# Buffer-reuse waits for the sync engine's loads of attention output tiles into the second layer norm and its transposes

A Trainium2 kernel in raw Bass, reviewed for correctness before it was run.

## The reference

~~~python
import numpy as np
import jax
import jax.numpy as jnp
def _softmax(x, axis=-1):
    return jax.nn.softmax(x, axis=axis)
def _gelu(x):
    return jax.nn.gelu(x, approximate=True)
def _silu(x):
    return jax.nn.silu(x)
def _sigmoid(x):
    return jax.nn.sigmoid(x)
def _layernorm(x, axis=-1, eps=1e-05):
    m = jnp.mean(x, axis=axis, keepdims=True)
    v = jnp.var(x, axis=axis, keepdims=True)
    return (x - m) / jnp.sqrt(v + eps)
def _scatter_add(tgt, idx, src, axis=0):
    return tgt.at[idx].add(src)
def _segment_sum(src, seg, n):
    return jax.ops.segment_sum(src, seg, n)
kernel_name = 'mk_seq_preln_d1_jaxref_r4_43890f'
def setup_inputs(seed: int=0):
    np.random.seed(seed)
    _w = jnp.asarray
    def _L0_attn_setup():
        import jax, jax.numpy as jnp
        import numpy as np
        HEADS = 32
        key = jax.random.key(seed)
        ks = jax.random.split(key, 5)
        H = 1024
        B, S = (2, 512)
        w_scale = 1.0 / np.sqrt(H)
        return {'x': jax.random.normal(ks[0], (B, S, H), dtype=jnp.float32), 'attn_qkvw': jax.random.normal(ks[1], (H, 3 * H), dtype=jnp.float32) * w_scale, 'attn_qkvb': jax.random.normal(ks[2], (3 * H,), dtype=jnp.float32) * 0.02, 'attn_ow': jax.random.normal(ks[3], (H, H), dtype=jnp.float32) * w_scale, 'attn_ob': jax.random.normal(ks[4], (H,), dtype=jnp.float32) * 0.02}
    _L0_attn_in = _L0_attn_setup()
    def _L0_ffn_setup():
        import jax, jax.numpy as jnp
        import numpy as np
        D = 1024
        F = 2752
        B, S = (4, 512)
        key = jax.random.key(seed)
        k_x, k_g, k_u, k_d = jax.random.split(key, 4)
        scale = 0.02
        return {'x': jax.random.normal(k_x, (B, S, D), dtype=jnp.float32), 'W_gate': jax.random.normal(k_g, (F, D), dtype=jnp.float32) * scale, 'W_up': jax.random.normal(k_u, (F, D), dtype=jnp.float32) * scale, 'W_down': jax.random.normal(k_d, (D, F), dtype=jnp.float32) * scale}
    _L0_ffn_in = _L0_ffn_setup()
    _d = {'L0_attn_x': _L0_attn_in['x'], 'L0_attn_attn_qkvw': _L0_attn_in['attn_qkvw'], 'L0_attn_attn_qkvb': _L0_attn_in['attn_qkvb'], 'L0_attn_attn_ow': _L0_attn_in['attn_ow'], 'L0_attn_attn_ob': _L0_attn_in['attn_ob'], 'L0_ffn_W_gate': _L0_ffn_in['W_gate'], 'L0_ffn_W_up': _L0_ffn_in['W_up'], 'L0_ffn_W_down': _L0_ffn_in['W_down']}
    _x0 = _d['L0_attn_x']
    _d['L0_attn_x'] = jax.random.normal(jax.random.fold_in(jax.random.key(seed), 1), (2, 1024, 1024), dtype=_x0.dtype)
    del _x0
    return _d
def reference(L0_attn_x, L0_attn_attn_qkvw, L0_attn_attn_qkvb, L0_attn_attn_ow, L0_attn_attn_ob, L0_ffn_W_gate, L0_ffn_W_up, L0_ffn_W_down):
    def _L0_attn_ref(x, attn_qkvw, attn_qkvb, attn_ow, attn_ob):
        import jax, jax.numpy as jnp
        import numpy as np
        HEADS = 32
        B, S, H = x.shape
        hd = H // HEADS
        scale = 1.0 / np.sqrt(hd)
        qkv = x @ attn_qkvw + attn_qkvb
        qkv = qkv.reshape(B, S, 3, HEADS, hd)
        q = jnp.transpose(qkv[:, :, 0], (0, 2, 1, 3))
        k = jnp.transpose(qkv[:, :, 1], (0, 2, 1, 3))
        v = jnp.transpose(qkv[:, :, 2], (0, 2, 1, 3))
        scores = jnp.einsum('bhqd,bhkd->bhqk', q, k) * scale
        probs = jax.nn.softmax(scores, axis=-1)
        ctx = jnp.einsum('bhqk,bhkd->bhqd', probs, v)
        ctx = jnp.transpose(ctx, (0, 2, 1, 3)).reshape(B, S, H)
        return ctx @ attn_ow + attn_ob
    def _L0_ffn_ref(x, W_gate, W_up, W_down):
        import jax, jax.numpy as jnp
        import numpy as np
        D = 1024
        F = 2752
        B, S = (4, 512)
        out_shape = x.shape[:-1] + (W_down.shape[0],)
        xt = x.reshape(-1, x.shape[-1])
        up = xt @ W_up.T
        gate = jax.nn.silu(xt @ W_gate.T)
        y = gate * up @ W_down.T
        return y.reshape(out_shape)
    x = L0_attn_x
    x = x + _L0_attn_ref(_layernorm(x, axis=-1), L0_attn_attn_qkvw, L0_attn_attn_qkvb, L0_attn_attn_ow, L0_attn_attn_ob)
    x = x + _L0_ffn_ref(_layernorm(x, axis=-1), L0_ffn_W_gate, L0_ffn_W_up, L0_ffn_W_down)
    return x
_drawn_inputs = setup_inputs
def setup_inputs(seed=0):
    import zlib
    import numpy as np
    out = dict(_drawn_inputs(seed))
    spreads = {}
    factors = {'L0_attn_attn_qkvb': 2.756, 'L0_attn_attn_ob': 2.815}
    for name, (base, spread) in spreads.items():
        noise = np.random.default_rng([zlib.crc32(name.encode()), seed]).standard_normal(out[name].shape)
        drawn = base * np.exp(spread * noise) if base else spread * noise
        out[name] = jnp.asarray(drawn.astype(out[name].dtype))
    for name, factor in factors.items():
        out[name] = (out[name] * factor).astype(out[name].dtype)
    return out
~~~

## The kernel before

This version deadlocked:

~~~text
DeadlockException: Deadlock detected!
simulate(): machine quiescent with 28 timeline(s) still parked — deadlock:
  core 0 I-11759: parked on DeviceAcquire { device: Engine { engine: PE, component: WAIT_STAGE }, role: OTHER, parts: DeviceParts { mask: 65535, mode: 0 } }
  core 0 I-11759: parked on SemWait { wait: SyncWait { sync_type: semaphore, id: 111, ant_name: Some("v_n"), wait_mode: sem_ge_imm, wait_value: Some(18), wait_reg: None }, receive_overhead_ns: 29 }
  core 0 I-11760: parked on DeviceAcquire { device: Engine { engine: PE, component: WAIT_STAGE }, role: OTHER, parts: DeviceParts { mask: 65535, mode: 0 } }
  core 0 I-11761: parked on DeviceAcquire { device: Engine { engine: PE, component: WAIT_STAGE }, role: OTHER, parts: DeviceParts { mask: 65535, mode: 0 } }
  core 0 I-11762: parked on DeviceAcquire { device: Engine { engine: PE, component: WAIT_STAGE }, role: OTHER, parts: DeviceParts { mask: 65535, mode: 0 } }
  core 0 I-11763: parked on DeviceAcquire { device: Engine { engine: PE, component: WAIT_STAGE }, role: OTHER, parts: DeviceParts { mask: 65535, mode: 0 } }
  core 0 I-11764: parked on DeviceAcquire { device: Engine { engine: PE, component: WAIT_STAGE }, role: OTHER, parts: DeviceParts { mask: 65535, mode: 0 } }
  core 0 I-11765: parked on DeviceAcquire { device: Engine { engine: PE, component: WAIT_STAGE }, role: OTHER, parts: DeviceParts { mask: 65535, mode: 0 } }
[cut]
~~~

Parts that the change does not touch are left out, as marked.

~~~python
import concourse.bass as bass
from concourse import mybir
from contextlib import ExitStack
B, S, H, HEADS, HD, F = 2, 1024, 1024, 32, 32, 2752
P = 128
KT = H // P
TT = S // P
NF = (F + P - 1) // P
FL = F - (NF - 1) * P
GH = 8
NG = HEADS // GH
ALL = B * HEADS
VW = 66
NPU = 5
LAG = 3
LEAD = 48
PACE = 3
AHEAD = 11
EPS = 1e-5
SCALE = HD ** -0.5
POOL_PL = (1, 4, 7, 10, 13)
NU = NF - 1
CH = NF // 2
AHEAD_G = 5
RING = 7
NW = 3 * NG
FIRST = [(0,), (1,), (2, 3), (4, 5), (6, 7)]
PLACE = [(0, 1, 2, 3, 4, 5, 6), (1, 2, 4, 0, 3, 6, 5)]
def schedule():
# ... lines 30 to 55 left out
    follow["ohi"] = lambda i, n: [(2, ("olo", i, n))]
    follow["olo"] = lambda i, n: ([(1, ("oload", i + 2))] if i < 2 and n == 3 else []) + ([(3, ("oready", i // 2))] if i % 2 and n == 3 else [])
    follow["cin"] = lambda c, half: [(14 if c < B * KT - 1 else 7, ("cdiv", c, half))]
    follow["cdiv"] = lambda c, half: [(5 if c < B * KT - 1 else 4, ("ch", c, half))]
# ... lines 60 to 92 left out
    def bank(rest=1):
        while len(groups) >= 2 and clock[0] < made.get(groups[-2], clock[0]) + rest:
            yield None
    def past(g):
        while g >= 2 and ("ctx", GH * (g - 1) - 1, TT - 1, 1) not in made:
            yield None
    def v_group(g):
# ... lines 100 to 113 left out
    def qk_chunk(c, what):
        i = 3 * (c // 2) + 1 + what
        loaded(i)
        until("wlo", i, 3)
        if c == B * KT - 1 and what == 1:
            defer(1, "oload", 0)
            defer(2, "oload", 1)
            defer(4, "ctload", 0)
            defer(6, "boload")
            for n in range(2):
                defer(8 + 2 * n, "xrload", n)
                defer(18 + 2 * n, "xbo", n)
        if c == KT - 1 and what == 0:
            for t in range(3):
                defer(2 + 3 * t, "nload", 1, t)
        for half in range(2):
            if c == KT - 1 and what == 1 and half == 1:
                yield from turned(0)
                yield from turned(1)
                defer(5, "nload", 1, 3)
            if c == B * KT - 1 and what == 1 and half == 1:
                for i in range(2):
                    for n in range(4):
                        defer(2 + 5 * i + n + n // 2, "ohi", i, n)
            yield from bank()
            for k in range(KT):
# ... lines 140 to 143 left out
                yield 3
        if c % 2 and not (c == KT - 1 and what == 1):
            loaded(i + 2)
    def turned(t):
# ... lines 148 to 169 left out
    def project(b):
# ... lines 171 to 176 left out
        for t in range(TT):
            n = TT * b + t
            for half in range(2):
# ... lines 180 to 182 left out
                for k in range(KT):
# ... lines 184 to 187 left out
                    yield 3
                if half == 0 and 3 <= n + 2 < B * TT:
                    while n + 2 == TT and ("cst", B * KT - 1, 1) not in made:
                        yield None
                    while n and ("ystore", n - 1) not in made:
                        yield None
                    defer(2, "ctload", n + 2)
# ... lines 195 to 246 left out
    def scores(j, t, half):
        step("a", j, t, half)
        if t == TT - 1 and half == 1:
            step("mm", j)
            defer(2, "mrow", j)
# ... lines 252 to 314 left out
    def context(j, t, half):
        if t == 0 and half == 0:
            while ("v", j // GH, TT - 1, KT - 1) not in made:
                more()
# ... lines 319 to 331 left out
    for u in range(last):
        j, t, half = u // 16, u // 2 % TT, u % 2
        if u % 16 == 0:
            load_stack(j + 2)
        if u % 8 == 4 and u < 64:
            step("sload", u // 8)
            defer(4, "sstat", u // 8)
        if u == 66:
            step("rstd", 1)
        if sums and u % 4 == 2:
            c = sums.pop(0)
            inverse(c)
            parts += [(u + 9, c, 0), (u + 40, c, 1)]
        if parts and u >= parts[0][0]:
            _, c, h = parts.pop(0)
            until("rst", c)
# ... lines 348 to 382 left out
def feed_forward(step):
# ... lines 384 to 410 left out
    for i, (u, q) in enumerate(order):
        want = needs[min(i + AHEAD_G, len(order) - 1)]
        for v in (want[0] - 1, want[0]):
            for r in range(operands(v) if v >= 0 else 0):
                if (v, r) <= want and (v, r) not in split:
                    if r == 0 and v:
                        step("gs", v)
                    split.add((v, r))
                    step("gsp", v, r)
                    if r == operands(v) - 1 and v + 2 < hidden:
                        step("gin", v + 2)
        step("g", u, q)
# ... lines 423 to 444 left out
    for v in range(visits):
# ... lines 446 to 456 left out
        for c in range(2):
            step("y", v, c)
            if c == 0 and v:
                if v + 1 < visits:
                    step("hsp", 2 * v + 2)
# ... lines 462 to 477 left out
def of_part(c, half):
    return 2 * c + half + 1
def of_tr(n, t, g):
    return (n * TT + t) * 2 + g + 1
def of_norm(n, t):
# ... lines 483 to 507 left out
def on_pool(n):
    return n % 16 in POOL_PL and n // 16 < ALL - 1
def pool_lows(n):
    heads = min(n // 16, ALL - 1)
# ... lines 512 to 519 left out
SEMS = ["d_const", "d_w", "g_wh", "v_wl", "p_tr", "a_xh", "v_xl", "v_st", "v_var", "a_sd", "v_rq", "v_n", "d_s", "v_ss",
# ... lines 521 to 527 left out
def program(nc, x, wqkv, bqkv, wo, bo, wgu, wt, wd, ident, out):
    f32, f32r = mybir.dt.float32, mybir.dt.float32r
    ALU, ACT, AX = mybir.AluOpType, mybir.ActivationFunctionType, mybir.AxisListType
    ctx = ExitStack()
    with ctx:
        s = {name: ctx.enter_context(nc.semaphore(name)) for name in SEMS}
        ps = [ctx.enter_context(nc.psum_tensor(f"ps{i}", [P, 512], f32)) for i in range(8)]
        def sb(name, shape, dt=f32):
            return ctx.enter_context(nc.sbuf_tensor(name, shape, dt))
# ... lines 537 to 595 left out
        def internal(name, shape):
            return nc.dram_tensor(name, shape, f32, kind="Internal").ap()
# ... lines 598 to 641 left out
        def pe_program(e):
# ... lines 643 to 649 left out
            for what, *at_ in plan:
                if what == "tr":
                    n, t, g = at_
                    if n == 1:
                        bk = ps[6 + groups % 2]
                        pe.wait_ge(*freed[groups % 2])
                        freed[groups % 2] = ("v_xl", of_tr(n, t, g))
                        groups += 1
                        src = turn[n][t]
                    elif n == 0:
                        bk = ps[2 * (t % 2) + g]
                        src = ln_n[t % 4]
                        if t >= 2:
                            pe.wait_ge("v_xl", of_tr(n, t - 2, g))
                    else:
                        bk, src = tr_bank(n, t, g), turn[n][t]
# ... lines 666 to 677 left out
                    for k in range(4):
                        i = e.transpose(bk[:, P * k:P * k + P], src[:, P * (4 * g + k):P * (4 * g + k) + P], idt[:, :])
                    i.then_inc(s["p_tr"], 1)
                elif what == "v":
                    g, t, k = at_
                    if k == 0:
# ... lines 684 to 687 left out
                        freed[nb] = ("v_vl", of_v(g, t))
                        pe.wait_ge("v_xl", of_tr(g // NG, t if g % NG == 0 else TT - 1, 1))
                    z, w = tile_of(t), 3 * g % 2
                    i = product3(ps[6 + nb][:, 0:256], xh[:, k, z], xl[:, k, z], wh[:, w, k, :], wl[:, w, k, :], k, k == KT - 1)
                    if k == KT - 1:
                        i.then_inc(s["p_v"], 1)
                elif what == "qk":
                    c, kind, half, k = at_
                    u = 3 * (c // 2) + 1 + kind
                    if k == 0:
                        nb = groups % 2
                        groups += 1
                        pe.wait_ge("v_wl", of_split(u))
                        pe.wait_ge("v_xl", of_tr(c // KT, TT - 1, 1))
                        pe.wait_ge(*freed[nb])
                        freed[nb] = ("v_ql", of_qk(c, kind, half))
# ... lines 704 to 783 left out
                elif what == "y":
                    v, c = at_
                    banks = [ps[4 + 2 * (v % 2) + half] for half in range(2)]
                    if c == 0 and v >= 2:
                        pe.wait_ge("v_y", 2 * (v - 1))
                    elif c == 0:
# ... lines 790 to 808 left out
        def act_program(e):
            act = Line(e, s)
            for what, *at_ in plan:
# ... lines 812 to 820 left out
                elif what == "trh":
# ... lines 822 to 826 left out
                    else:
                        bk = ps[2 * (t % 2) + g]
                    act.wait_ge("p_tr", of_tr(n, t, g))
                    e.activation(xh[:, 4 * g:4 * g + 4, tile_of(t)], bk[:, :].rearrange("p (k c) -> p k c", k=4), ACT.Copy).then_inc(s["a_xh"], 1)
                elif what == "vh":
# ... lines 832 to 835 left out
                    else:
                        act.wait_ge("p_tr", of_tr(0, TT - 1, 1) if g else 0)
                    src = ps[6 + bank_of["v", g, t]][:, 0:256].rearrange("p (h d) -> p h d", d=HD)
                    e.activation(vt[g % 2][:, t, :, 0:HD], src, ACT.Copy).then_inc(s["a_vh"], 1)
                elif what == "qh":
# ... lines 841 to 844 left out
                    act.wait_ge("d_const", 32)
                    act.wait_ge("p_tr", of_tr(c // KT, TT - 1, 1))
                    act.wait_ge(f"d_stg{sl}", 32 * ((n - 1) // 2))
                    bias = bqkv_c[:, KT * kind + c % KT:KT * kind + c % KT + 1]
# ... lines 849 to 878 left out
                elif what == "e":
                    n, i = at_
                    act.wait_ge("d_bs", 16 * (4 * (n - 2) + i))
                    for q, m, g in ((0, 0, 0), (5, 0, 1), (2, 1, 0), (6, 1, 1)):
                        act.wait_ge("p_tr", of_tr(n, 2 * i + m, g))
                        src = tr_bank(n, m, g)[:, :].rearrange("p (k c) -> p k c", k=4)
                        e.activation(eb[:, q, :, :], src, ACT.Copy).then_inc(s["a_e"], 1)
# ... lines 886 to 896 left out
                elif what == "gsp":
                    u, q = at_
                    n = of_operand(u, q) - 1
                    act.wait_ge(f"d_g{u % 2}", 16 * (u // 2 + 1))
                    if u % NF < NU and q in (1, 2, 3, 6):
                        act.wait_ge("g_s", of_weights(u, {1: 2, 2: 1, 3: 0, 6: 3}[q]))
                    act.wait_ge("p_g", ring_free(n))
# ... lines 904 to 946 left out
        def dve_program(e):
# ... lines 948 to 964 left out
            for what, *at_ in plan:
                if what == "norm":
# ... lines 967 to 980 left out
                    for t in tiles:
                        dve.wait_ge("p_tr", of_tr(0, t - 4, 1) if t >= 4 else 0)
                        e.tensor_scalar(ln_n[t % 4][:, :], ln_x[t % 4][:, :], mv[:, 0, t, 0:1], rq[:, 0, t:t + 1],
                                        ALU.subtract, ALU.mult).then_inc(s["v_n"], 1)
# ... lines 985 to 1012 left out
                elif what == "trl":
                    n, t, g = at_
                    bk = ps[6 + bank_of["tr", n, t, g]] if n == 1 else ps[2 * (t % 2) + g]
                    dve.wait_ge("a_xh", of_tr(n, t, g))
                    z, k = tile_of(t), slice(4 * g, 4 * g + 4)
                    e.tensor_tensor(xl[:, k, z], bk[:, :].rearrange("p (k c) -> p k c", k=4), xh[:, k, z], ALU.subtract).then_inc(s["v_xl"], 1)
# ... lines 1019 to 1037 left out
                elif what == "ones":
                    dve.wait_ge("p_tr", of_tr(0, TT - 1, 1))
                    for i in range(3):
                        e.memset(kst[i][96:98, :].bitcast(f32), -1.0).then_inc(s["v_one"], 1)
# ... lines 1042 to 1088 left out
                elif what == "e":
# ... lines 1090 to 1092 left out
                    dve.wait_ge("d_bs", 16 * (4 * (n - 2) + i))
                    dve.wait_ge("p_tr", of_tr(n, 2 * i + 1, 1))
                    dve.wait_ge("a_e", first + 3)
                    e.tensor_tensor(eb[:, 3, :, :], b12, eb[:, 0, :, :], ALU.subtract).then_inc(s["v_e"], 1)
                    e.tensor_tensor(eb[:, 2, :, :], b22, eb[:, 2, :, :], ALU.subtract).then_inc(s["v_e"], 1)
                    dve.wait_ge("v_e", first + 1)
                    e.tensor_tensor(eb[:, 1, :, :], b22, eb[:, 3, :, :], ALU.subtract).then_inc(s["v_e"], 1)
                    dve.wait_ge("v_e", first + 3)
                    e.scalar_tensor_tensor(eb[:, 4, :, :], b21, -1.0, eb[:, 1, :, :], ALU.mult, ALU.add).then_inc(s["v_e"], 1)
                elif what == "bsp":
                    b, m = at_
                    q, n = PLACE[b][m], 7 * b + m
                    for i in range(2):
                        z = slice(2 * i, 2 * i + 2)
                        dve.wait_ge("a_bh", of_block(b, m) - 1 + i)
                        e.tensor_tensor(bl[q][:, z, :], braw[n % 2][:, z, :], bh[q][:, z, :], ALU.subtract).then_inc(s["v_bl"], 1)
                elif what == "gsp":
                    u, q = at_
                    n = of_operand(u, q) - 1
                    dve.wait_ge("a_gh", n + 1)
                    e.tensor_tensor(gl[n % RING][:, :, :], gu_operand(u, q), gh[n % RING][:, :, :], ALU.subtract).then_inc(s["v_gl"], 1)
                elif what == "g":
                    u, q = at_
                    if q == 0:
                        continue
                    n = of_product(u, q)
                    bk = ps[(n - 1) % 4]
                    dve.wait_ge("p_g", n)
                    if u % NF == NU:
                        dve.wait_ge("a_x", u + 1)
                        if q == 1:
                            dve.wait_ge("v_h", of_hidden(u - 1, 1))
                        to = (gu, gx)[q - 1]
                        e.tensor_tensor(to[:, :], bk[:, :], gx[:, :], ALU.add).then_inc(s["v_po"], 1)
                    elif q == 1:
                        dve.wait_ge("a_x", u + 1)
                        dve.wait_ge("v_h", of_hidden(u - 1, 1) if u else 0)
                        e.tensor_tensor(gu[:, :], bk[:, :], gx[:, :], ALU.add).then_inc(s["v_po"], 1)
                    elif q == 2:
                        dve.wait_ge("v_po", of_sum(u, 0))
                        if u:
                            dve.wait_ge("d_hs0", 16 * u)
                        else:
                            dve.wait_ge("d_ys1", 16 * 5)
                        e.tensor_tensor(gy[:, :], bk[:, :], gu[:, :], ALU.add).then_inc(s["v_po"], 1)
                    elif q == 3:
                        dve.wait_ge("d_hs1", 16 * u)
                        dve.wait_ge("v_po", of_sum(u, 1))
                        e.tensor_tensor(gz[:, :], bk[:, :], gy[:, :], ALU.add).then_inc(s["v_po"], 1)
                        e.tensor_tensor(gu[:, :], bk[:, :], gu[:, :], ALU.add).then_inc(s["v_po"], 1)
                    elif q == 4:
                        dve.wait_ge("v_po", of_sum(u, 2))
                        e.scalar_tensor_tensor(gy[:, :], bk[:, :], -1.0, gy[:, :], ALU.mult, ALU.add).then_inc(s["v_po"], 1)
                    elif q == 5:
                        e.tensor_tensor(gx[:, :], bk[:, :], gx[:, :], ALU.add).then_inc(s["v_po"], 1)
                    else:
                        dve.wait_ge("v_po", of_sum(u, 3))
                        e.tensor_tensor(gu[:, :], bk[:, :], gu[:, :], ALU.add).then_inc(s["v_po"], 1)
                elif what == "mul":
                    u, half = at_
                    w = slice(0 if u % NF < NU else P - FL, P)
                    gate, up = (gx, gu)[half], (gy, gz)[half]
                    dve.wait_ge("a_sl", of_hidden(u, half))
                    if u % NF < NU:
                        dve.wait_ge("v_po", of_sum(u, 4 if half == 0 else 2))
                    e.tensor_tensor(up[w, :], up[w, :], gate[w, :], ALU.mult).then_inc(s["v_h"], 1)
                elif what == "dsp":
                    f, = at_
                    dve.wait_ge("a_dh", f + 1)
                    if f == NF - 1:
                        for i in range(2):
                            dve.wait_ge(f"d_hs{i}", 16 * B * NF)
                    e.tensor_tensor(dl[f][:, :], draw[draw_of(f)][:, :], dh[f][:, :], ALU.subtract).then_inc(s["v_dl"], 1)
                elif what == "hsp":
                    m, = at_
                    c = m % 2
                    dve.wait_ge("p_y", m - 1)
                    if c == 0:
                        dve.wait_ge("a_hh", of_parts(m))
                        e.tensor_tensor(hl[c][:, :, :], hraw[c][:, :, :], hh[c][:, :, :], ALU.subtract).then_inc(s["v_hl"], 1)
                    else:
                        i = CH - 1
                        dve.wait_ge("a_hh", of_parts(m))
                        e.tensor_tensor(hh[c][FL:P, i, :], hraw[c][FL:P, i, :], hl[c][FL:P, i, :], ALU.subtract).then_inc(s["v_hs"], 1)
                        e.tensor_tensor(hl[c][:, 0:i, :], hraw[c][:, 0:i, :], hh[c][:, 0:i, :], ALU.subtract).then_inc(s["v_hl"], 1)
                elif what == "yadd":
                    v, = at_
                    for half in range(2):
                        dve.wait_ge("p_y", of_y(v, half if v == B * TT - 1 else 1))
                        dve.wait_ge(f"d_yi{half}", 16 * (v + 1))
                        bk = ps[4 + 2 * (v % 2) + half]
                        e.tensor_tensor(yb[half][:, :], bk[:, :], yb[half][:, :], ALU.add).then_inc(s["v_y"], 1)
        def pool_program(e):
            pool = Line(e, s)
            for what, *at_ in plan:
                if what == "whi":
                    i, n = at_
                    sl, z = i % 2, slice(2 * n, 2 * n + 2)
                    pool.wait_ge("d_w", 16 * (i + 1))
                    if i >= 2:
                        g, kind = divmod(i - 2, 3)
                        if kind == 0:
                            pool.wait_ge("p_v", of_v(g, TT - 1))
                        else:
                            pool.wait_ge("p_qk", of_qk(2 * g + 1, kind - 1, 1))
                    e.tensor_scalar(wh[:, sl, z], wraw[:, z, :], 1.0, 0.0, ALU.mult, ALU.add).then_inc(s["g_wh"], 1)
                elif what == "pl":
                    j, t, half = at_
                    n = of_tile(j, t, half)
                    sl = (n - 1) % NPU
                    if on_pool(n - 1):
                        pool.wait_ge("a_ph", n)
                        e.tensor_tensor(pl[sl][:, :], pu[sl][:, :], ph[sl][:, :], ALU.subtract).then_inc(s["g_pl"], 1)
                elif what == "cdiv":
                    c, half = at_
                    n = of_part(c, half)
                    i = int(n == 2 * B * KT)
                    pool.wait_ge(f"d_c{i}", 96 if i else 96 * n)
                    e.tensor_tensor(ca[i][:, :], ca[i][:, :], cb[i][:, :], ALU.add).then_inc(s["g_cs"], 1)
                    pool.wait_ge("g_cs", 2 * n - 1)
                    e.tensor_tensor(ca[i][:, :], ca[i][:, :], cr[i][:, :], ALU.mult).then_inc(s["g_cs"], 1)
                elif what == "xbo":
                    n, = at_
                    pool.wait_ge(f"d_xr{n % 3}", 16 * (n // 3 + 1))
                    pool.wait_ge("d_bo", 16)
                    e.tensor_tensor(xr[n % 3][:, :], xr[n % 3][:, :], bo_b[:, :], ALU.add).then_inc(s["g_xr"], 1)
                elif what == "gs":
                    u, = at_
                    if u % NF < NU:
                        (a11, a12), (a21, a22) = ([graw[u % 2][:, kind, 4 * k:4 * k + 4, :] for k in range(2)] for kind in range(2))
                        s0, s1 = (gs[u % 2][n][:, :, :] for n in range(2))
                        pool.wait_ge(f"d_g{u % 2}", 16 * (u // 2 + 1))
                        if u >= 2:
                            pool.wait_ge("v_gl", of_operand(u - 2, operands(u - 2) - 1))
                        else:
                            pool.wait_ge("g_xr", B * TT)
                            pool.wait_ge("d_cs", 32 * of_part(B * KT - 1, 1))
                        e.tensor_tensor(s0, a21, a22, ALU.add).then_inc(s["g_s"], 1)
                        pool.wait_ge("g_s", of_weights(u, 0))
                        e.tensor_tensor(a21, a11, a21, ALU.subtract).then_inc(s["g_s"], 1)
                        e.tensor_tensor(s1, s0, a11, ALU.subtract).then_inc(s["g_s"], 1)
                        pool.wait_ge("g_s", of_weights(u, 2))
                        pool.wait_ge("v_gl", of_operand(u, 1))
                        e.tensor_tensor(s1, a12, s1, ALU.subtract).then_inc(s["g_s"], 1)
        def sp_program(e):
            sp = Line(e, s)
            def copy(dst, src, name):
                dst, src = (a.bitcast(f32) if a.dtype == f32r else a for a in (dst, src))
                e.dma_start(dst, src).then_inc(s[name], 16)
            for what, *at_ in plan:
                if what == "xload":
                    t, = at_
                    sp.wait_ge("v_n", of_norm(0, t - 4) if t >= 4 else 0)
                    copy(ln_x[t % 4][:, :], x[0, tile_of(t), :], f"d_x{t % 4}")
                    if t == 1:
                        copy(idt[:, :], ident, "d_const")
                        copy(bqkv_c[:, :], bqkv, "d_const")
                elif what == "sload":
                    t, = at_
                    sp.wait_ge("v_ss", t)
                    copy(ln_s[:, :], x[1, tile_of(t), :], "d_s")
                elif what == "nload":
                    n, t = at_
                    if n == 1:
                        if t in (3, 4):
                            sp.wait_ge(f"d_stg{t - 3}", 32 * (of_qk(KT - 1, 1, 1) // 2))
                        elif t > 4:
                            sp.wait_ge("p_tr", of_tr(1, t - 5, 1))
                        src = x[1, tile_of(t), :]
                    else:
                        if n == 2 and t == 0:
                            sp.wait_ge("d_cs", 32 * of_part(B * KT - 1, 1))
                            sp.wait_ge("p_st", of_tile(ALL - 1, TT - 1, 1))
                            sp.wait_ge("p_a", of_tile(ALL - 1, TT - 1, 1))
                        elif t < 2:
                            sp.wait_ge("p_tr", of_tr(2, TT - 2 + t, 1))
                        else:
                            sp.wait_ge("p_tr", of_tr(n, t - 2, 1))
                        r = tile_at(t) + TT * (n - 2)
                        if n == 2:
                            sp.wait_ge(f"d_ys{r % 3}", 16 * (r // 3 + 1))
                        else:
                            for i in range(3):
                                sp.wait_ge(f"d_ys{i}", 16 * len(range(i, B * TT, 3)))
                        src = y_d[n - 2, tile_of(tile_at(t)), :]
                    copy(turn[n][t][:, :], src, f"d_n{t}")
                elif what == "wload":
                    i, = at_
                    sp.wait_ge("v_wl", of_split(i - 1) if i else 0)
                    g, kind = divmod(i % NW, 3)
                    copy(wraw[:, :, :], wqkv[(2, 0, 1)[kind], g], "d_w")
                elif what == "qkst":
                    c, kind, half = at_
                    n = of_qk(c, kind, half)
                    sl = (n - 1) % 2
                    sp.wait_ge("v_ql", n)
                    for part in range(2):
                        copy((q_d, k_d)[kind][part, tile_of(c), halves(half)], stg[sl][:, part, :], f"d_stg{sl}")
                elif what == "stack":
                    j, = at_
                    m = of_qk(j // 4, 1, 1)
                    sp.wait_ge("d_stg0", 32 * (m // 2))
                    sp.wait_ge("d_stg1", 32 * (m // 2))
                    sp.wait_ge("p_st", of_tile(j - 3, TT - 1, 1) if j >= 3 else 0)
                    rows = slice(HD * j, HD * j + HD)
                    for r, (qp, kp) in enumerate(((0, 0), (0, 1), (1, 0))):
                        copy(qst[j % 3][HD * r:HD * r + HD, :], q_d[qp, rows, :], f"d_st{j % 3}")
                        copy(kst[j % 3][HD * r:HD * r + HD, :], k_d[kp, rows, :], f"d_st{j % 3}")
                elif what == "mst":
                    j, = at_
                    sp.wait_ge("v_ml", j + 1)
                    copy(qst[j % 3][96:97, :], mh[:, j % 2, :], f"d_m{j % 2}")
                    copy(qst[j % 3][97:98, :], ml[:, j % 2, :], f"d_m{j % 2}")
                elif what == "ust":
                    j, = at_
                    sp.wait_ge("a_u", 2 * (j + 1))
                    copy(c_d[0, HD * j:HD * j + HD, :], uu[j % 2][0:HD, :], f"d_u{j % 2}")
                    copy(c_d[1, HD * j:HD * j + HD, :], uu[j % 2][HD:2 * HD, :], f"d_u{j % 2}")
                    copy(z_d[j:j + 1, :], uu[j % 2][64:65, :], f"d_u{j % 2}")
                elif what == "zin":
                    c, = at_
                    for i in range(2):
                        sp.wait_ge(f"d_u{i}", 48 * (4 * c + 4) // 2)
                    sp.wait_ge(f"d_r{c % 2}", 16 * (c // 2))
                    copy(zt[c % 2][:, :], z_d[4 * c:4 * c + 4, :].rearrange("h (a n) -> (h a) n", n=HD), f"d_z{c % 2}")
                elif what == "rst":
                    c, = at_
                    sp.wait_ge("v_r", c + 1)
                    copy(r_d[4 * c:4 * c + 4, :].rearrange("h (a n) -> (h a) n", n=HD), zt[c % 2][:, :], f"d_r{c % 2}")
                elif what == "cin":
                    c, half = at_
                    n = of_part(c, half)
                    i, z, q = int(n == 2 * B * KT), tile_of(c), halves(half)
                    sp.wait_ge(f"d_r{c % 2}", 16 * (c // 2 + 1))
                    if i:
                        sp.wait_ge("p_pv", of_tile(ALL - 1, TT - 1, 1))
                    else:
                        sp.wait_ge("d_cs", 32 * (n - 1))
                        sp.wait_ge("v_ss", TT)
                    copy(ca[i][:, :], c_d[0, z, q], f"d_c{i}")
                    copy(cb[i][:, :], c_d[1, z, q], f"d_c{i}")
                    for h in range(4):
                        copy(cr[i][HD * h:HD * h + HD, :], r_d[4 * c + h, q].partition_broadcast(HD), f"d_c{i}")
                elif what == "cst":
                    c, half = at_
                    n = of_part(c, half)
                    i, z, q = int(n == 2 * B * KT), tile_of(c), halves(half)
                    sp.wait_ge("v_cl", n)
                    copy(n_d[0, z, q], ch[i][:, :], "d_cs")
                    copy(n_d[1, z, q], cl[i][:, :], "d_cs")
                elif what == "oload":
                    i, = at_
                    if i == 0:
                        sp.wait_ge("v_wl", of_split(B * NW - 1))
                    elif i == 1:
                        sp.wait_ge("p_qk", of_qk(B * KT - 1, 0, 1))
                    else:
                        sp.wait_ge("v_ol", 4 * (i - 1))
                    copy(oraw[i % 2][:, :, :], wo[i], f"d_o{i % 2}")
                elif what == "boload":
                    sp.wait_ge("p_tr", of_tr(1, TT - 1, 1))
                    copy(bo_b[:, :], bo.partition_broadcast(P), "d_bo")
                elif what == "ctload":
                    n, = at_
                    b, t = divmod(n, TT)
                    if n < 3:
                        sp.wait_ge("p_qk", of_qk(B * KT - 1, int(n > 0), 1))
                        sp.wait_ge("p_v", of_v(B * NG - 1, TT - 1))
                    else:
                        sp.wait_ge("p_o", of_o(n - 3, 1))
                    sp.wait_ge("d_cs", 32 * of_part(KT * b + KT - 1, 1))
                    for part in range(2):
                        src = n_d[part, H * b:H * b + H, tile_of(t)].rearrange("(k p) c -> p k c", p=P)
                        copy(ct[n % 3][:, part, :, :], src, f"d_ct{n % 3}")
                elif what == "xrload":
                    n, = at_
                    b, t = divmod(n, TT)
                    if n >= 3:
                        sp.wait_ge(f"d_ys{n % 3}", 16 * (n // 3))
                        sp.wait_ge("v_os", n - 2)
                    elif n == 2:
                        for i in range(2):
                            sp.wait_ge(f"d_stg{i}", 32 * (of_qk(B * KT - 1, 1, 1) // 2))
                    else:
                        sp.wait_ge("p_tr", of_tr(1, TT - 1, 1))
                    copy(xr[n % 3][:, :], x[b, tile_of(t), :], f"d_xr{n % 3}")
                elif what == "ystore":
                    n, = at_
                    b, t = divmod(n, TT)
                    sp.wait_ge("v_o", of_o(n, 1))
                    copy(y_d[b, tile_of(t), :], xr[n % 3][:, :], f"d_ys{n % 3}")
                elif what == "bst":
                    n, i = at_
                    sp.wait_ge("a_e", of_pair(n, i))
                    sp.wait_ge("v_e", of_pair(n, i))
                    copy(b_d[n - 2, :, :, :, tile_of(i)], eb[:, :, :, :], "d_bs")
                elif what == "bload":
                    b, m = at_
                    n = 7 * b + m
                    sp.wait_ge("d_bs", 16 * 4 * (b + 1))
                    if n >= 2:
                        sp.wait_ge("v_bl", of_block(0, n - 2))
                    elif n == 0:
                        sp.wait_ge("p_pv", of_tile(ALL - 1, TT - 1, 1))
                        for i in range(2):
                            sp.wait_ge(f"d_u{i}", 48 * ALL // 2)
                            sp.wait_ge(f"d_m{i}", 32 * ALL // 2)
                        sp.wait_ge("d_cs", 32 * of_part(B * KT - 1, 1))
                    copy(braw[n % 2][:, :, :], b_d[b, :, PLACE[b][m], :, :], f"d_b{n % 2}")
                elif what == "gin":
                    u, = at_
                    if u >= 2:
                        sp.wait_ge("v_gl", of_operand(u - 2, operands(u - 2) - 1))
                    elif u:
                        sp.wait_ge("p_o", of_o(B * TT - 2, 1))
                    else:
                        sp.wait_ge("v_ol", 16)
                    if u % NF < NU:
                        copy(graw[u % 2][:, :, :, :], wgu[u % NF], f"d_g{u % 2}")
                    else:
                        copy(graw[u % 2][:, 0, :, :], wt, f"d_g{u % 2}")
                elif what == "hst":
                    u, half = at_
                    b, f = divmod(u, NF)
                    sp.wait_ge("v_h", of_hidden(u, half))
                    w = slice(0 if f < NU else P - FL, P)
                    copy(h_d[b, P * f:P * f + (P if f < NU else FL), halves(half)], (gy, gz)[half][w, :], f"d_hs{half}")
                elif what == "dload":
                    f, = at_
                    if f >= 2:
                        sp.wait_ge("v_dl", f - 1)
                    elif f:
                        sp.wait_ge("v_bl", of_block(1, 6))
                    if f < NF - 1:
                        copy(draw[draw_of(f)][:, :], wd[P * f:P * f + P, :], f"d_d{draw_of(f)}")
                    else:
                        copy(draw[draw_of(f)][0:FL, :], wd[P * f:P * f + FL, :], f"d_d{draw_of(f)}")
                        copy(draw[draw_of(f)][FL:P, :], wd[P * f:P * f + FL, :], f"d_d{draw_of(f)}")
                elif what == "hin":
                    m, = at_
                    v, c = divmod(m, 2)
                    b, q = v // TT, tile_of(v % TT)
                    for i in range(2):
                        sp.wait_ge(f"d_hs{i}", 16 * NF * (b + 1))
                    if m >= 2:
                        sp.wait_ge("v_hl", m - 1)
                    else:
                        sp.wait_ge("v_bl", of_block(1, 6))
# ... lines 1441 to 1462 left out
        for step in plan:
            what, *at_ = step
            if what in ("v", "qk", "o") and at_[-1] == 0:
                bank_of[step[:-1]] = taken["bg"] % 2
                taken["bg"] += 1
            elif what == "tr" and at_[0] == 1:
                bank_of[step] = taken["bg"] % 2
                taken["bg"] += 1
# ... lines 1471 to 1479 left out
def kernel(L0_attn_x, L0_attn_attn_qkvw, L0_attn_attn_qkvb, L0_attn_attn_ow, L0_attn_attn_ob,
# ... lines 1481 to 1501 left out
    args = [nc.dram_tensor(f"in_{n}", a.shape, mybir.dt.from_np(a.dtype), kind="ExternalInput").ap() for n, a in arrays.items()]
    args.append(nc.dram_tensor("out_0", (B, S, H), mybir.dt.float32, kind="ExternalOutput").ap())
# ... lines 1504 to 1507 left out
~~~

## The change

The sync engine reloads the attention block's output tiles from `y_d` so they can be normalised and transposed for the feed-forward layer. The passes `n == 2` and `n == 3` (one per batch) rotate through two SBUF tiles. Each load must wait until the transpose that last read its tile has finished. The change reorders the branches. Loads with `t >= 2` wait on the same pass, the first two loads of pass 3 wait on the tail of pass 2, and the first two loads of pass 2 wait for the attention phase to release the memory.

~~~diff
--- before.py
+++ after.py
@@ -1259,16 +1259,16 @@
                         elif t > 4:
                             sp.wait_ge("p_tr", of_tr(1, t - 5, 1))
                         src = x[1, tile_of(t), :]
                     else:
-                        if n == 2 and t == 0:
+                        if t >= 2:
+                            sp.wait_ge("p_tr", of_tr(n, t - 2, 1))
+                        elif n == 3:
+                            sp.wait_ge("p_tr", of_tr(2, TT - 2 + t, 1))
+                        else:
                             sp.wait_ge("d_cs", 32 * of_part(B * KT - 1, 1))
                             sp.wait_ge("p_st", of_tile(ALL - 1, TT - 1, 1))
                             sp.wait_ge("p_a", of_tile(ALL - 1, TT - 1, 1))
-                        elif t < 2:
-                            sp.wait_ge("p_tr", of_tr(2, TT - 2 + t, 1))
-                        else:
-                            sp.wait_ge("p_tr", of_tr(n, t - 2, 1))
                         r = tile_at(t) + TT * (n - 2)
                         if n == 2:
                             sp.wait_ge(f"d_ys{r % 3}", 16 * (r // 3 + 1))
                         else:
~~~

## The check

The check is the build for the chip, then a run in the instruction-level simulator with its race detector on. The run must end, and the outputs must be finite and agree with the reference within bounds. The ways it can end:

A. it passes
B. a data race: two accesses to the same memory (SBUF, PSUM or DRAM) that nothing orders, a PSUM bank conflict among them
C. a semaphore race: a wait that different increments can meet, or an increment or clear that is not ordered with a wait and can change what the wait sees
D. deadlock or hang: instructions wait on each other for ever, whether the build finds the cycle, the simulator stops, or the run times out
E. NaN or inf turns up in an output or on the way
F. wrong values: finite, but they differ from the reference by more than the check allows
G. a read of memory that was never written or still holds another tile's data, or an access out of bounds
H. the build refuses the kernel: no space, an operand or instruction that the hardware rules do not allow, or a check of the builder such as low-precision accumulation
I. the chip stops the program with an error

## The review, before the run

**The stall in the earlier version.** PE is parked on `v_n` >= 18. If norms are numbered eight per pass, 18 is pass 2, tile 1, so tile 0 (17) had already been normalised. In the old code `nload(2, 1)` fell into `elif t < 2` and waited for `of_tr(2, TT - 2 + t, 1)`. With `of_tr` that is (2·8+7)·2+1+1 = 48, the last transpose of the same pass. That transpose needs `nnorm(2, 1)`, which needs this load, so the cycle matches the parked wait exactly.

**New branches, case by case.**
- (2,0) and (2,1) wait on `d_cs`, `p_st` and `p_a`, all final attention values. (2,0) already met them in the deadlocked run, so (2,1) adds no new condition.
- (2,t≥2) waits for `of_tr(2, t-2, 1)`: 34 for t=2, up to 44 for t=7. Each is an earlier tile of the same parity.
- (3,0) and (3,1) wait for 46 and 48, the transposes of (2,6) and (2,7), the last users of each parity.
- (3,t≥2) waits for 50 and up, again two tiles back.

Every wait points backward, and only (2,1) differs from before.

**Reuse of the two tiles.** DVE writes the tile in `nnorm`, PE reads it in both transposes, and `p_tr` at g=1 covers both because PE completes in order. The next DMA write follows that wait, so WAR and WAW are ordered. Placement of `turn[2][1]` is in omitted lines. If it lies over the stacks, `p_st` and `p_a` for the last head cover the readers.

**DRAM reads of `y_d`.** Pass 2 waits on `d_ys{r % 3}` at 16·(r//3+1). Store r+3 cannot raise that count early, because `xrload` r+3 first waits for the same value. Pass 3 waits for 6, 5 and 5 stores, which sum to 16.

**`eb` and `b_d`.** ACT and DVE both wait `d_bs` at 16·(4(n-2)+i) before overwriting `eb`. `bst` waits for all four `a_e` and all four `v_e` of its pair. `bload` waits for 64·(b+1). These increments are serial, since the next pair cannot start before the previous store lands.

**PSUM banks in `e`.** This is the least settled visible code. DVE starts at `a_e` >= `first + 3`, while ACT's fourth copy still reads bank (1,1). DVE's second operation reads `b22`, and the algebra makes that the same bank. No semaphore orders those two reads. The Trainium skill page on PSUM says simultaneous reads of one bank by ScalarE and VectorE collide. On time they miss: DVE's first operation takes about (151+512)/0.96 ≈ 690 ns, while ACT's fourth copy needs roughly 520–610 ns and starts no later. No write is involved, so an ordinary race check has nothing to report.

**The arithmetic of `e`.** b12−b11, b22−b12, b22−(b12−b11), then minus b21 are the Winograd operand sums. The in-place `eb[:, 2]` follows ACT's third copy, and the `v_e` waits order the RAW pairs.

**Feed-forward, now reached.**
- `gs` overwrites `s1` only after `v_gl` of operand 1.
- `gin` u+2 follows the last `v_gl` of u, which covers Pool's last read through operand 6's wait on `g_s`.
- `gy` and `gz` are rewritten only after `d_hs0` / `d_hs1` at 16·u. For u=0, `gy` waits for five stores on `d_ys1`.
- `dsp` for the last f waits for all 44 hidden stores per half, which must be issued earlier in the plan.

**Least trust.** The least trusted place is the `e` phase together with the omitted bank-free waits in `tr` and the plan order of `nload` against `bst`. The deadlocked run never got past tile 1 of pass 2, so it gives no evidence there. `bst(2,0)` must precede `nload(2,6)` on SP, which a schedule built in dependency order gives. Shapes, dtypes and numerics are unchanged.

A 0.60, B 0.14, C 0.03, D 0.11, E 0.01, F 0.06, G 0.03, H 0.01, I 0.01

Forecast: A.

## The result

The version failed with a data race.

~~~text
PsumBankConflict: PSUM bank conflict (core 0): DVE READ(ps3) and the earlier Activation READ(ps3) both use PSUM bank 3, partitions 0-31, and nothing orders them: the earlier instruction is Activation instruction #2395 and engine DVE is only synchronized with Activation instructions through #2394. Two engines may not access one 2048-byte PSUM bank within the same 32-partition quadrant at the same time, reads included and whether or not their bytes overlap (here partitions 0-127 on Activation and 0-127 on DVE): the bank is one single-ported RAM per partition and the hardware does not arbitrate. On trn2 the NEFF runs to completion and NRT reports TRAINIUM_NC_ERROR_TYPE_PSUM_COLLISION (NRT_EXEC_COMPLETED_WITH_ERR, code 1004), a colliding read can return corrupted data and a colliding Activation or DVE write is mostly dropped; measured for every pairing of a PE write, an Activation read or write and a DVE read or write in one block, clean across quadrants and across banks. Order the two with a semaphore wait, or put them on different banks. (neuron-cc's scheduler fences such pairs, in a pass concourse does not run; Tile serializes the accesses to each PSUM bank.)
Prior Instruction I-23367 : ACT Activation wait:S[p_tr]>=36 out=[dt.float32@eb_133_set+3072:[[3584, 128], [1, 512]]] in=[dt.float32@ps3_set:[[512, 128], [1, 512]], 0, 1, 0] func=ActivationFunctionType.Copy  update:S[a_e]++1
Current Instruction I-29454 : DVE TensorTensor out=[dt.float32@eb_133_set+1024:[[3584, 128], [1, 512]]] in=[dt.float32@ps3_set:[[512, 128], [1, 512]], dt.float32@eb_133_set+1024:[[3584, 128], [1, 512]]] op=AluOpType.subtract  update:S[v_e]++1
~~~

## The repair

A later version passed the same check. Against the failing version:

~~~diff
--- before.py
+++ after.py
@@ -1088,18 +1088,19 @@
                     e.tensor_tensor(xr[n % 3][:, z], ps[6 + bank_of["o", n, half]][:, :], xr[n % 3][:, z], ALU.add).then_inc(s["v_o"], 1)
                 elif what == "e":
                     n, i = at_
                     first = of_pair(n, i) - 4
                     b12, b21, b22 = (tr_bank(n, m, g)[:, :].rearrange("p (k c) -> p k c", k=4) for m, g in ((1, 0), (0, 1), (1, 1)))
                     dve.wait_ge("d_bs", 16 * (4 * (n - 2) + i))
                     dve.wait_ge("p_tr", of_tr(n, 2 * i + 1, 1))
                     dve.wait_ge("a_e", first + 3)
                     e.tensor_tensor(eb[:, 3, :, :], b12, eb[:, 0, :, :], ALU.subtract).then_inc(s["v_e"], 1)
+                    dve.wait_ge("a_e", first + 4)
                     e.tensor_tensor(eb[:, 2, :, :], b22, eb[:, 2, :, :], ALU.subtract).then_inc(s["v_e"], 1)
                     dve.wait_ge("v_e", first + 1)
                     e.tensor_tensor(eb[:, 1, :, :], b22, eb[:, 3, :, :], ALU.subtract).then_inc(s["v_e"], 1)
                     dve.wait_ge("v_e", first + 3)
                     e.scalar_tensor_tensor(eb[:, 4, :, :], b21, -1.0, eb[:, 1, :, :], ALU.mult, ALU.add).then_inc(s["v_e"], 1)
                 elif what == "bsp":
                     b, m = at_
                     q, n = PLACE[b][m], 7 * b + m
                     for i in range(2):
@@ -1218,20 +1219,21 @@
                     e.tensor_tensor(xr[n % 3][:, :], xr[n % 3][:, :], bo_b[:, :], ALU.add).then_inc(s["g_xr"], 1)
                 elif what == "gs":
                     u, = at_
                     if u % NF < NU:
                         (a11, a12), (a21, a22) = ([graw[u % 2][:, kind, 4 * k:4 * k + 4, :] for k in range(2)] for kind in range(2))
                         s0, s1 = (gs[u % 2][n][:, :, :] for n in range(2))
                         pool.wait_ge(f"d_g{u % 2}", 16 * (u // 2 + 1))
                         if u >= 2:
                             pool.wait_ge("v_gl", of_operand(u - 2, operands(u - 2) - 1))
+                        elif u:
+                            pool.wait_ge("g_xr", B * TT)
                         else:
-                            pool.wait_ge("g_xr", B * TT)
                             pool.wait_ge("d_cs", 32 * of_part(B * KT - 1, 1))
                         e.tensor_tensor(s0, a21, a22, ALU.add).then_inc(s["g_s"], 1)
                         pool.wait_ge("g_s", of_weights(u, 0))
                         e.tensor_tensor(a21, a11, a21, ALU.subtract).then_inc(s["g_s"], 1)
                         e.tensor_tensor(s1, s0, a11, ALU.subtract).then_inc(s["g_s"], 1)
                         pool.wait_ge("g_s", of_weights(u, 2))
                         pool.wait_ge("v_gl", of_operand(u, 1))
                         e.tensor_tensor(s1, a12, s1, ALU.subtract).then_inc(s["g_s"], 1)
         def sp_program(e):
@@ -1414,19 +1416,19 @@
                 elif what == "hst":
                     u, half = at_
                     b, f = divmod(u, NF)
                     sp.wait_ge("v_h", of_hidden(u, half))
                     w = slice(0 if f < NU else P - FL, P)
                     copy(h_d[b, P * f:P * f + (P if f < NU else FL), halves(half)], (gy, gz)[half][w, :], f"d_hs{half}")
                 elif what == "dload":
                     f, = at_
                     if f >= 2:
-                        sp.wait_ge("v_dl", f - 1)
+                        sp.wait_ge("v_dl", f - 1 if f < NF - 1 else f)
                     elif f:
                         sp.wait_ge("v_bl", of_block(1, 6))
                     if f < NF - 1:
                         copy(draw[draw_of(f)][:, :], wd[P * f:P * f + P, :], f"d_d{draw_of(f)}")
                     else:
                         copy(draw[draw_of(f)][0:FL, :], wd[P * f:P * f + FL, :], f"d_d{draw_of(f)}")
                         copy(draw[draw_of(f)][FL:P, :], wd[P * f:P * f + FL, :], f"d_d{draw_of(f)}")
                 elif what == "hin":
                     m, = at_
~~~

## Which parts matter

Each of these was run through the same check:

- only the part of the repair at lines 1097 to 1097 (from `e.tensor_tensor(eb[:, 2, :, :], b22, eb[:, 2, :, :], ALU.subtract).the`) of the failing version: deadlocked ("DeadlockException: Deadlock detected! / simulate(): machine quiescent with 20 timeline(s) still parked — deadlock: /   core 0 I-12150: parked on SemWait { wait: SyncWait { sync_type: semaphore, id: 182, ant_name: Some("v_gl"), wait_mode: sem_ge_imm, wait_value: Some(2), wait_reg: None }, receive_overhead_ns: 12 }")
- only the part of the repair at lines 1227 to 1228 (from `else:`) of the failing version: failed with a data race, as before
- only the part of the repair at lines 1423 to 1423 (from `sp.wait_ge("v_dl", f - 1)`) of the failing version: failed with a data race, as before
- the repair without its part at lines 1097 to 1097 (from `e.tensor_tensor(eb[:, 2, :, :], b22, eb[:, 2, :, :], ALU.subtract).the`) of the failing version: failed with a data race, as before
- the repair without its part at lines 1227 to 1228 (from `else:`) of the failing version: deadlocked ("DeadlockException: Deadlock detected! / simulate(): machine quiescent with 20 timeline(s) still parked — deadlock: /   core 0 I-12150: parked on SemWait { wait: SyncWait { sync_type: semaphore, id: 182, ant_name: Some("v_gl"), wait_mode: sem_ge_imm, wait_value: Some(2), wait_reg: None }, receive_overhead_ns: 12 }")
- the repair without its part at lines 1423 to 1423 (from `sp.wait_ge("v_dl", f - 1)`) of the failing version: failed with a data race ("RaceCondition: Single-core race (core 0) / WRITE(draw0_180) without proper synchronization with prior op WRITE(draw0_180) that updates d_d0 to 176, but this WRITE only waited on d_d0 >= 160. Both are SDMA packets (numbered per (queue, engine) ring, over the whole run, in the order their producers registered them): prior is packets on HWDGE queue of SP (qSPDynamicHW) engines 0,1,2,3,4,5,6,7,8,9,10,11,12,13,14,15 (#1437 on engine 0); current is packets on HWDGE queue of SP (qSPDynamicHW) engines 0,1,2,3,4,5,6,7,8,9,10,11,12,13,14,15 (#1438 on engine 0): th")

## Why

**The fault.** It lies in the `e` step of pass 2, which the branch change allowed to run. On ACT, a pair is four copies in the order `(0, 0, 0), (5, 0, 1), (2, 1, 0), (6, 1, 1)`, each adding one to `a_e`. The fourth reads the bank of tile (m, g) = (1, 1). DVE names that bank `b22`. DVE waits only for three copies:

`dve.wait_ge("a_e", first + 3)`

It then issues the subtraction on `b12`, and directly after it `e.tensor_tensor(eb[:, 2, :, :], b22, eb[:, 2, :, :], ALU.subtract)`. Nothing makes that second operation wait for ACT's fourth copy.

**Matching the message.**
- The ACT instruction waits for `p_tr` >= 36. With `of_tr`, (2·8+1)·2+1+1 = 36, which is n = 2, t = 1, g = 1. The pair is therefore `e` with n = 2 and i = 0.
- Its output starts at element 3072 of a 3584-element row. Index 6 of seven 512-element blocks starts there, so this is the fourth copy.
- The DVE output starts at 1024, which is index 2, the second operation.
- DVE is "only synchronized with Activation instructions through #2394", which is the third copy. The fourth is #2395.

Both read `ps3`. The data need no ordering, since both are reads. The bank rule does, because the Trainium skill page on PSUM forbids ScalarE and VectorE on one bank and quadrant at once, reads included. DVE's `p_tr` wait proves only that PE has finished.

**The repair for this fault.** The added `dve.wait_ge("a_e", first + 4)` stands before the second operation. It orders the fourth copy ahead of both `b22` reads, the third operation included. The `b12` and `b21` reads were already covered, since those tiles are ACT's third and second copies. This is a real ordering, and the accesses become serial. The repair without this line failed with the data race as before, and this line alone gets past it.

**Two other faults, hidden behind it.** Neither of the other two parts changes the race when applied alone. Both are needed to pass.

- *Pool's wait.* Without the part at 1227 the run deadlocks, with an instruction parked on `v_gl` >= 2. In code order, `gs` for u = 0 waits for `g_xr` >= `B * TT`, which is 16, before it makes `g_s`. ACT's `gsp` for operand 1 waits for `g_s`, and DVE's `gsp` follows ACT. In the code shown, `g_xr` is raised only by `xbo`, also on Pool. If `gs` for u = 0 stands before the last `xbo` in Pool's order, Pool blocks itself and `v_gl` never reaches 2. The repair moves that wait to u = 1. The plan order is in lines left out, and the message shows only one of 20 parked timelines, so this chain is inferred.

- *The last `dload`.* Without the part at 1423 there is a write-write race on `draw0`: the prior write takes `d_d0` to 176, the current one waited only for 160. `NF` is 22, so the last f is 21 and the old wait was `v_dl` >= 20, meaning `dsp` through f = 19. If f = 21 reuses the tile that f = 20 filled, as the message indicates, it must wait for 21. The repaired line does so. `draw_of` itself is left out.

**The change under review.** The reordered `nload` branches are kept in the passing version. They removed the earlier deadlock and did not create this race; they let execution reach it.

**Not settled.** The message reports one conflict. That the later pairs conflict too follows from the same code but is not run.

## On a chip

The fault can do harm on a chip: the Trainium skill page on PSUM says two engines reading one bank and quadrant at the same time raise a collision error (status 1004), and the readers mostly get wrong data, which here would enter the operands in `eb`. Whether the two reads overlap in time is not shown: ACT's fourth copy and DVE's first operation can run together, and only their durations could keep the `b22` read of DVE's second operation clear of that copy.

## The review in hindsight

The review found the exact fault and chose another letter. It wrote that "No semaphore orders those two reads", named the bank and cited the collision rule, then closed the suspicion with "On time they miss" and "an ordinary race check has nothing to report".

The first of those steps is an estimate of about 690 ns against 520–610 ns. Durations do not order two engines, and an unordered pair stays unordered however wide the margin. The second step assumed a checker that looks only for writes. The statement of the check lists "a PSUM bank conflict among them" under B, and the skill page it cited counts reads against reads. Taken together, those were enough before any run: three `a_e` increments waited for, four copies issued, the fourth and DVE's second operation on one bank.

Its branch trace of `nload` was right: the passing version keeps those lines. It also rightly placed the least trust in the `e` phase.

The other two faults depend on `draw_of` and, as inferred above, on the plan order of `gs` against `xbo`, both in lines left out, so missing them is no fault of the reading.

## What to carry to other kernels

When ACT and DVE both read PSUM, count the increments of ACT's semaphore against the copies it issues, and match each DVE read to the copy that uses the same bank. Two reads of one bank and quadrant by different engines need an order as much as a write does, and an estimate of durations is not an order. When a change clears a deadlock, read the code that has never yet run as if it were new: here it held one bank conflict, and two more faults behind that one.
